# A change to a kernel

A Trainium2 kernel in raw Bass. Each change is traced through the code before it is run; then its result is given, and at the end why.

## The inputs

From the reference program:

~~~python
kernel_name = 'mk_recurrent_d1_jaxref_r8_af526f'
_drawn_inputs = setup_inputs
def setup_inputs(seed: int=0):
    np.random.seed(seed)
    _w = jnp.asarray
    def _L0_attn_setup():
        import jax, jax.numpy as jnp
        import numpy as np
        B_SZ, T, D_MODEL, N_STATE = (4, 512, 128, 32)
        D_FF = (int(8 / 3 * D_MODEL) + 7) // 8 * 8
        EPS = 1e-06
        def _rmsnorm(x, w):
            rms = jnp.sqrt(jnp.mean(x * x, axis=-1, keepdims=True) + EPS)
            return x / rms * w
        key = jax.random.key(seed)
        ks = jax.random.split(key, 8)
        return {'x': jax.random.normal(ks[0], (B_SZ, T, D_MODEL), dtype=jnp.float32), 'log_lambda': jax.random.normal(ks[1], (N_STATE,), dtype=jnp.float32) * 0.5 + 3.0, 'B_w': jax.random.normal(ks[2], (N_STATE, D_MODEL), dtype=jnp.float32) / np.sqrt(D_MODEL), 'C_w': jax.random.normal(ks[3], (D_MODEL, N_STATE), dtype=jnp.float32) / np.sqrt(N_STATE), 'D_skip': jnp.zeros((D_MODEL,), dtype=jnp.float32), 'ssm_norm_w': jnp.ones((D_MODEL,), dtype=jnp.float32), 'ffn_norm_w': jnp.ones((D_MODEL,), dtype=jnp.float32), 'w1': jax.random.normal(ks[4], (D_FF, D_MODEL), dtype=jnp.float32) / np.sqrt(D_MODEL), 'w2': jax.random.normal(ks[5], (D_MODEL, D_FF), dtype=jnp.float32) / np.sqrt(D_FF), 'w3': jax.random.normal(ks[6], (D_FF, D_MODEL), dtype=jnp.float32) / np.sqrt(D_MODEL)}
    _L0_attn_in = _L0_attn_setup()
    def _L0_ffn_setup():
        import jax, jax.numpy as jnp
        import numpy as np
        E = 8
        D = 128
        H = 256
        TOP_K = 2
        key = jax.random.key(seed)
        k_x, k_g, k_w1, k_w2 = jax.random.split(key, 4)
        B, S = (4, 256)
        inp = {'input': jax.random.normal(k_x, (B, S, D), dtype=jnp.float32), 'Wg': jax.random.normal(k_g, (D, E), dtype=jnp.float32) * 0.02, 'W1': jax.random.normal(k_w1, (E, D, H), dtype=jnp.float32) * 0.02, 'b1': jnp.zeros((E, H), dtype=jnp.float32), 'W2': jax.random.normal(k_w2, (E, H, D), dtype=jnp.float32) * 0.02, 'b2': jnp.zeros((E, D), dtype=jnp.float32)}
        return inp
    _L0_ffn_in = _L0_ffn_setup()
    _d = {'L0_attn_x': _L0_attn_in['x'], 'L0_attn_log_lambda': _L0_attn_in['log_lambda'], 'L0_attn_B_w': _L0_attn_in['B_w'], 'L0_attn_C_w': _L0_attn_in['C_w'], 'L0_attn_D_skip': _L0_attn_in['D_skip'], 'L0_attn_ssm_norm_w': _L0_attn_in['ssm_norm_w'], 'L0_attn_ffn_norm_w': _L0_attn_in['ffn_norm_w'], 'L0_attn_w1': _L0_attn_in['w1'], 'L0_attn_w2': _L0_attn_in['w2'], 'L0_attn_w3': _L0_attn_in['w3'], 'L0_ffn_Wg': _L0_ffn_in['Wg'], 'L0_ffn_W1': _L0_ffn_in['W1'], 'L0_ffn_b1': _L0_ffn_in['b1'], 'L0_ffn_W2': _L0_ffn_in['W2'], 'L0_ffn_b2': _L0_ffn_in['b2']}
    _x0 = _d['L0_attn_x']
    _d['L0_attn_x'] = jax.random.normal(jax.random.fold_in(jax.random.key(seed), 1), (16, 512, 128), dtype=_x0.dtype)
    del _x0
    return _d
def setup_inputs(seed=0):
    import zlib
    import numpy as np
    out = dict(_drawn_inputs(seed))
    spreads = {'L0_attn_D_skip': (0.0, 0.8),
     'L0_attn_ssm_norm_w': (1.0, 0.6),
     'L0_attn_ffn_norm_w': (1.0, 0.6),
     'L0_ffn_b1': (0.0, 0.313),
     'L0_ffn_b2': (0.0, 0.1)}
    factors = {}
    for name, (base, spread) in spreads.items():
        noise = np.random.default_rng([zlib.crc32(name.encode()), seed]).standard_normal(out[name].shape)
        drawn = base * np.exp(spread * noise) if base else spread * noise
        out[name] = jnp.asarray(drawn.astype(out[name].dtype))
    for name, factor in factors.items():
        out[name] = (out[name] * factor).astype(out[name].dtype)
    return out
~~~

## The kernel

This version passes the check below. Parts that the changes do not touch are left out, as marked.

~~~python
from contextlib import ExitStack
import concourse.bass as bass
from concourse import mybir
P = 128
D = 128
B = 16
T = 512
TT = T // P
TILES = B * TT
QUADS = B // 4
QT = 4 * TT
NS = 32
# ... lines 13 to 23 left out
BLOCK = D + 2
S0, TOKEN = 0, D
X0, S_LO, S_HI = BLOCK, BLOCK + D, BLOCK + D + 1
U0, C_LO, C_HI = 2 * BLOCK, 2 * BLOCK + D, 2 * BLOCK + D + 1
ROW = 3 * BLOCK
IN_W = NS + E
RING = 16
# ... lines 31 to 33 left out
ROOT_ROUNDS = 3
ROOT_STEPS = 1 + 3 * ROOT_ROUNDS
ROOT_GUESS = 1597463007.0
LATE = 2
ON_TIME = B - LATE
# ... lines 39 to 49 left out
def build(nc, x, log_lambda, B_w, C_w, D_skip, ssm_norm_w, ffn_norm_w, w1, w2, w3, Wg, W1, b1, W2, b2, out):
    x_v = x.rearrange("b (p j) d -> b p j d", p=P)
    out_rows = out.rearrange("b t d -> (b t) d")
    with ExitStack() as ctx:
# ... lines 54 to 57 left out
        def sem(name):
            return ctx.enter_context(nc.semaphore(name))
        slots = nc.dram_tensor("slots", [SLOT_TILES * P, ROW], F32)
        rows = sb("rows", [P, TILES, ROW])
# ... lines 62 to 69 left out
        Dw_row = sb("Dw_row", [P, D])
# ... lines 71 to 86 left out
        variances, roots = sb("variances", [P, 2, TILES]), sb("roots", [P, 2, TILES])
        var_rms, var_eps = variances[:, 0], variances[:, 1]
        a_all, rstd = roots[:, 0], roots[:, 1]
        newton = sb("newton", [P, 2 * QT])
        t1, t2 = sb("t1", [P, QT]), sb("t2", [P, QT])
        shift, q, rrms = sb("shift", [P, TILES]), sb("q", [P, TILES]), sb("rrms", [P, TILES])
# ... lines 93 to 141 left out
        def both_of(p):
            at = 2 * RING + 2 * p % RING
            tiles = slice(at, at + len(pair_tiles(p)))
            return rows[:, tiles, D:2 * D], rows[:, tiles, 2 * D:3 * D]
# ... lines 146 to 153 left out
        x_loaded = [sem(f"x{g}_loaded") for g in range(B)]
        small_loaded, in_loaded, ffn_loaded = sem("small_loaded"), sem("in_loaded"), sem("ffn_loaded")
        W1_loaded, b1_loaded, W2_loaded = [sem(f"W1_loaded{k}") for k in range(2)], sem("b1_loaded"), sem("W2_loaded")
        b2_loaded = sem("b2_loaded")
        pad_made, pad_written, scattered = sem("pad_made"), sem("pad_written"), sem("scattered")
        pool_step, ident_made, pool_consts, dve_consts = sem("pool_step"), sem("ident_made"), sem("pool_consts"), sem("dve_consts")
        masks_made, tables_made, tokens_made = sem("masks_made"), sem("tables_made"), sem("tokens_made")
        bw_t, cw_t, in_w_made, C_hi_done, C_lo_done = sem("bw_t"), sem("cw_t"), sem("in_w_made"), sem("C_hi_done"), sem("C_lo_done")
        in_w_summed, in_w_flat_made, gap_scaled = sem("in_w_summed"), sem("in_w_flat_made"), sem("gap_scaled")
        lam_tanh_done, lam_done, Dw_made = sem("lam_tanh_done"), sem("lam_done"), sem("Dw_made")
        ffn_w_t, ffn_hi, ffn_lo, w2T_done = sem("ffn_w_t"), sem("ffn_hi"), sem("ffn_lo"), sem("w2T_done")
        W1_shifted = sem("W1_shifted")
# ... lines 166 to 172 stand in the diff
        bu_t, hs_done, hs_hi_done, hs_lo_done = sem("bu_t"), sem("hs_done"), sem("hs_hi_done"), sem("hs_lo_done")
        rank_mm, rank_read, lean_step = sem("rank_mm"), sem("rank_read"), sem("lean_step")
        v_factor, v_factor_act, v_done, c_mm, x1_done = sem("v_factor"), sem("v_factor_act"), sem("v_done"), sem("c_mm"), sem("x1_done")
        table_step, tile_table, tile_table_t, experts_done = sem("table_step"), sem("tile_table"), sem("tile_table_t"), sem("experts_done")
        page_step, placed, sums_placed = sem("page_step"), sem("placed"), sem("sums_placed")
        sent_early, sums_sent = [sem(f"sent_early{g}") for g in range(ON_TIME, B)], sem("sums_sent")
        squared, msq_done, rz_done, z_pool, z_dve = sem("squared"), sem("msq_done"), sem("rz_done"), sem("z_pool"), sem("z_dve")
        z_t, z_hi_done, z_lo_done = sem("z_t"), sem("z_hi_done"), sem("z_lo_done")
        hid_mm, gate_done, gv_done, ffn_mm, s_done = sem("hid_mm"), sem("gate_done"), sem("gv_done"), sem("ffn_mm"), sem("s_done")
        slots_loaded = [sem(f"slots_loaded{i}") for i in range(RING)]
        sums_loaded = x_loaded
        stored = [sem(f"stored{i}") for i in range(RING)]
        x_t, x_T_done, W1_picked, wide_mm, relu_done, moe_mm = sem("x_t"), sem("x_T_done"), sem("W1_picked"), sem("wide_mm"), sem("relu_done"), sem("moe_mm")
        bias_scaled, bias_mixed, low_done, moe_done = sem("bias_scaled"), sem("bias_mixed"), sem("low_done"), sem("moe_done")
        silu_done, gated_done, out_done = sem("silu_done"), sem("gated_done"), sem("out_done")
        def tiles_of(quad):
            return slice(quad * QT, (quad + 1) * QT)
        def tile(g, j):
            return g * TT + j
# ... lines 192 to 201 left out
                eng.wait_ge(z_dve, g - POOL_ZS + 1)
        SCATTERS = {4: (0, 1), 5: (2,), 6: (4,), 7: (5,), 8: (6,), 9: (7,), 10: (8,), 11: (9, 14), 12: (10, 15), 13: (11,),
                    14: (12,), 15: (13,)}
        MORE_SCATTERS = {5: (3,)}
        FRONT = {0: 6, 2: 8, 3: 10, 4: 12, 6: 14}
        SCAN = {1: 1, 5: 2, 8: 3}
        U_STEPS = {0: (5, 6, 7), 1: (8,), 2: (9,), 3: (10,), 4: (11,), 5: (12, 13), 6: (14,), 7: (15,)}
        FACTOR_STEPS = {1: (8,), 2: (9,), 3: (10,), 4: (11,), 5: (12,), 6: (13,), 7: (14, 15)}
# ... lines 210 to 215 stand in the diff
        @block.sync
        def _(sp):
            def load_x(g):
                sp.dma_start(rows[:, g * TT:(g + 1) * TT, X0:X0 + D], x_v[g]).then_inc(x_loaded[g], 16)
# ... lines 220 to 222 left out
            def load_W1_row0(k):
# ... lines 224 to 226 left out
                sp.dma_start(W1_row0[:], W1[of, 0:1, :].rearrange("e d h -> d e h")
                             .to_broadcast([P, E // 2, H])).then_inc(W1_loaded[k], 16)
# ... lines 229 to 245 left out
            for n in range(0, SLOT_TILES, 13):
                sp.dma_start(slots.ap()[n * P:(n + 13) * P, :].rearrange("(n p) c -> p n c", p=P),
                             pad_row[:].unsqueeze(1).to_broadcast([P, 13, ROW])).then_inc(pad_written, 16)
# ... lines 249 to 251 left out
            sp.dma_start(b2_all, b2.rearrange("(o e) d -> o e d", o=1).to_broadcast([P, E, D])).then_inc(b2_loaded, 16)
# ... lines 253 to 269 left out
        def _(pool):
# ... lines 271 to 279 left out
            nc.gpsimd.iota(rows[:, :, TOKEN:TOKEN + 1].rearrange("p (g j) o -> p g (j o)", j=TT).bitcast(I32),
                           pattern=[[T, B], [1, TT]], base=0, channel_multiplier=TT)
            nc.gpsimd.memset(rows[:, :, TOKEN + 1:TOKEN + 2], 0.0).then_inc(tokens_made, 1)
# ... lines 283 to 287 left out
            at = 0
            for lo in range(E - 1):
                n = E - 1 - lo
                nc.gpsimd.memset(pair_lo[:, at:at + n], float(lo))
                nc.gpsimd.iota(pair_hi_i[:, at:at + n], pattern=[[1, n]], base=lo + 1, channel_multiplier=0)
                made = nc.gpsimd.iota(pair_code_i[:, at:at + n], pattern=[[1, n]], base=E * lo + lo + 1, channel_multiplier=0)
                at += n
# ... lines 295 to 304 stand in the diff
                pool.wait_ge(pool_step, 2)
                pool.wait_ge(var_done, k + 1)
                nc.gpsimd.tensor_tensor(a_all[:, of], var_rms[:, of], minus_half[:], ALU.pow).then_inc(a_done, 1)
                shifts(k)
            def rstd_pow(k):
                of = tiles_of(k)
                pool.wait_ge(var_done, k + 1)
# ... lines 312 to 339 stand in the diff
                of = tiles_of(k)
                pool.wait_ge(tanh_done, k + 1)
                pool.wait_ge(sign_done, k + 1)
                nc.gpsimd.tensor_tensor(lean[:], gap_tanh[:, of], sign[:, of], ALU.mult).then_inc(lean_step, 1)
                pool.wait_ge(lean_step, 2 * k + 1)
                nc.gpsimd.tensor_scalar(rows[:, of, S_LO], lean[:], 0.5, 0.5, ALU.mult, ALU.add)
                nc.gpsimd.tensor_scalar(rows[:, of, S_HI], lean[:], -0.5, 0.5, ALU.mult, ALU.add).then_inc(lean_step, 1)
                pool.wait_ge(lean_step, 2 * k + 2)
                for i in range(2):
                    nc.gpsimd.tensor_tensor(rows[:, of, C_LO + i], rows[:, of, S_LO + i], q[:, of], ALU.mult)
                pool.wait_ge(v_done, 4 * k + 4)
                nc.gpsimd.tensor_copy(rows[:, of, U0], rrms[:, of]).then_inc(row_ends_done, 1)
            def z_scale_factor(first, groups, done):
                of = slice(first * TT, (first + groups) * TT)
                pool.wait_ge(squared, first + groups)
                nc.gpsimd.tensor_scalar(msq[:, of], square_of[:, of], 1.0 / D, RMS_EPS, ALU.mult, ALU.add).then_inc(msq_done, 1)
                pool.wait_ge(msq_done, done + 1)
                nc.gpsimd.tensor_tensor(rz[:, of], msq[:, of], minus_half[:, 0:groups * TT], ALU.pow).then_inc(rz_done, 1)
            def z_scale(g):
                of = slice(g * TT, (g + 1) * TT)
                pool.wait_ge(rz_done, g + 1)
                if g == 1:
                    pool.wait_ge(Dw_made, 1)
                    pool.wait_ge(cw_t, 1)
                if g >= 2:
                    pool.wait_ge(z_t, g - 1)
                nc.gpsimd.tensor_tensor(z[g % 2][:], rows[:, of, S0:S0 + D], rz[:, of].unsqueeze(2).to_broadcast([P, TT, D]),
                                        ALU.mult).then_inc(z_pool, 1)
# ... lines 368 to 370 left out
            def scatter(g):
# ... lines 372 to 376 left out
                for j in range(TT):
                    t = tile(g, j)
                    nc.gpsimd.indirect_dma_start(slots.ap(), bass.IndirectOffsetOnAxis(ap=place_i[:, t:t + 1], axis=0),
                                                 rows[:, t, :], None).then_inc(scattered, 16)
            def scatter_before_sums(g):
                row_ready(g)
                x1_ready(pool, g)
                for j in range(TT):
                    t = tile(g, j)
                    nc.gpsimd.indirect_dma_start(slots.ap(), bass.IndirectOffsetOnAxis(ap=place_i[:, t:t + 1], axis=0),
                                                 rows[:, t, :], None).then_inc(sent_early[g - ON_TIME], 16)
            def scatter_sums(g):
                blocks = slots.ap().rearrange("n (k c) -> (n k) c", c=BLOCK)
                pool.wait_ge(sums_placed, 1)
                for j in range(TT):
                    at = (g - ON_TIME) * TT + j
                    if j == 0:
                        pool.wait_ge(s_done, g + 1)
                    elif g == B - 1 and j == TT // 2:
                        pool.wait_ge(s_done, g + 2)
                    nc.gpsimd.indirect_dma_start(blocks, bass.IndirectOffsetOnAxis(ap=sums_place[:, at:at + 1], axis=0),
# ... lines 398 to 411 stand in the diff
                if i == 0:
                    a_pow(2)
                    rstd_pow(2)
                    norm_scales(2)
                if i == 4:
                    a_pow(3)
                for g in V_STEPS.get(i, ()):
                    if i:
                        v_tiles(g)
# ... lines 421 to 425 left out
                for g in SQUARES.get(i, ()):
                    if g < POOL_ZS:
                        z_scale_factor(g, 1, g)
                if i + 2 < POOL_ZS:
                    z_scale(i + 2)
                if i == 4:
                    rstd_pow(3)
# ... lines 433 to 442 left out
            def gated(t):
                pool.wait_ge(sums_loaded[t % RING], 16 * (t // RING + 2))
                pool.wait_ge(silu_done, t // 2 + 1)
                nc.gpsimd.tensor_tensor(gated_of(t), row_of(t)[:, S0:S0 + D], silu_of(t), ALU.mult).then_inc(gated_done, 1)
# ... lines 447 to 460 left out
        def _(act):
# ... lines 462 to 464 left out
            act.dma_start(D_row, D_skip.rearrange("(o d) -> o d", o=1).to_broadcast([P, D])).then_inc(small_loaded, 16)
            act.dma_start(ssm_row, ssm_norm_w.rearrange("(o d) -> o d", o=1).to_broadcast([P, D])).then_inc(small_loaded, 16)
            act.dma_start(ffn_col[:], ffn_norm_w.rearrange("(d o) -> d o", o=1)).then_inc(small_loaded, 16)
            act.dma_start(Cw_raw.rearrange("d (b n) -> d b n", n=NS), C_w.unsqueeze(1).to_broadcast([D, 4, NS])).then_inc(small_loaded, 16)
            for k in range(4):
                act.dma_start(lam_raw[k * NS:(k + 1) * NS, :], log_lambda.rearrange("(n o) -> n o", o=1)).then_inc(small_loaded, 16)
            act.wait_ge(pool_step, 1)
            nc.scalar.activation(warm[:], ones[:, 0:1], ACT.Silu)
# ... lines 473 to 481 stand in the diff
                made.then_inc(u_act, 1)
            def u_T_copy(g):
                act.wait_ge(u_t, g + 1)
                if g >= 2:
                    act.wait_ge(in_mm, g - 1)
                nc.scalar.activation(u_T[g % 2][:], turns(g)[:], ACT.Copy).then_inc(u_T_done, 1)
            def in_copy(g):
                act.wait_ge(in_mm, g + 1)
                if g >= 8:
# ... lines 491 to 497 stand in the diff
                nc.scalar.activation(logits[:, g % 8 * TT:(g % 8 + 1) * TT, :], sums[:, :, NS:IN_W], ACT.Copy).then_inc(in_copied, 1)
            def v_factors(g):
                act.wait_ge(Dw_made, 1)
                act.wait_ge(q_done, g // 4 + 1)
                for j in range(TT):
                    t = tile(g, j)
                    made = nc.scalar.activation(rows[:, t, S0:S0 + D], Dw_row[:], ACT.Identity, bias=q[:, t:t + 1])
                made.then_inc(v_factor_act, 1)
            def gap_to_tanh(k):
                act.wait_ge(gap_done, k + 1)
                nc.scalar.activation(gap_tanh[:, tiles_of(k)], gap_q[:, tiles_of(k)], ACT.Tanh, scale=0.5).then_inc(tanh_done, 1)
# ... lines 509 to 539 left out
                made.then_inc(C_hi_done, 1)
            u_T_copy(0)
            u_T_copy(1)
# ... lines 543 to 558 stand in the diff
            act.wait_ge(ffn_w_t, 2)
            for c in range(FC):
                n = chunk_rows(c)
# ... lines 562 to 564 left out
            u_T_copy(4)
            square(1)
            u_T_copy(5)
            z_high(0)
            in_copy(4)
            u_tiles(4)
            in_copy(5)
            for i in range(B):
                silu(3 * i)
                silu(3 * i + 1)
                if i in SCAN:
                    hs_high(SCAN[i])
                for g in U_STEPS.get(i, ())[:1]:
                    u_tiles(g)
                if i in FRONT:
# ... lines 580 to 582 left out
                if i in FRONT:
                    in_copy(FRONT[i])
# ... lines 585 to 588 left out
                if i in FRONT:
                    in_copy(FRONT[i] + 1)
# ... lines 591 to 593 left out
                for g in U_STEPS.get(i, ())[1:]:
                    u_tiles(g)
                for g in FACTOR_STEPS.get(i, ()):
# ... lines 597 to 641 left out
        def _(dve):
# ... lines 643 to 651 left out
            def stats(g):
                dve.wait_ge(x_loaded[g], 16)
                for j in range(TT):
                    made = nc.vector.bn_stats(bn[:, tile(g % 8, j), :], rows[:, tile(g, j), X0:X0 + D])
                made.then_inc(stats_done, 1)
            def norm_factors(k):
                of = tiles_of(k)
                sums = [bn[:, tiles_of(k % 2), i] for i in range(6)]
                dve.wait_ge(stats_done, 4 * k + 4)
                nc.vector.tensor_tensor(mean_sum[:], sums[1], sums[4], ALU.add)
                nc.vector.tensor_tensor(mean_gap[:], sums[1], sums[4], ALU.subtract)
                nc.vector.tensor_tensor(square_sum[:], sums[2], sums[5], ALU.add).then_inc(ln_step, 1)
                dve.wait_ge(ln_step, 3 * k + 1)
                nc.vector.scalar_tensor_tensor(gap_square[:], mean_gap[:], 0.25, mean_gap[:], ALU.mult,
                                               ALU.mult).then_inc(ln_step, 1)
                nc.vector.tensor_scalar(minus_mean[:, of], mean_sum[:], -0.5, None, ALU.mult)
                dve.wait_ge(ln_step, 3 * k + 2)
                nc.vector.scalar_tensor_tensor(var[:], square_sum[:], 1.0 / D, gap_square[:], ALU.mult,
                                               ALU.add).then_inc(ln_step, 1)
                dve.wait_ge(ln_step, 3 * k + 3)
                nc.vector.tensor_scalar(var_eps[:, of], var[:], LN_EPS, None, ALU.add)
                nc.vector.tensor_scalar(var_rms[:, of], var[:], 1.0 + RMS_EPS, RMS_EPS * LN_EPS, ALU.mult,
                                        ALU.add).then_inc(var_done, 1)
            def reciprocal_roots(at, of, work, step, before):
                nc.vector.tensor_scalar(at.bitcast(I32), of.bitcast(I32), -0.5, ROOT_GUESS, ALU.mult, ALU.add).then_inc(step, 1)
                for r in range(ROOT_ROUNDS):
                    done = before + 1 + 3 * r
                    dve.wait_ge(step, done)
                    nc.vector.tensor_tensor(work, at, of, ALU.mult).then_inc(step, 1)
                    dve.wait_ge(step, done + 1)
# ... lines 682 to 690 stand in the diff
                dve.wait_ge(squared, first + 2)
# ... lines 692 to 704 stand in the diff
                sums = inps(g)[:, 0:TT * IN_W].rearrange("p (j c) -> p j c", c=IN_W)
                scales = a_all[:, g * TT:(g + 1) * TT].unsqueeze(2)
                nc.vector.tensor_tensor(bu_tok[:, 0, :, g % 4, :], sums[:, :, 0:NS], scales.to_broadcast([P, TT, NS]), ALU.mult)
                nc.vector.tensor_tensor(logits[:, g * TT:(g + 1) * TT, :], sums[:, :, NS:IN_W], scales.to_broadcast([P, TT, E]),
                                        ALU.mult).then_inc(in_copied, 1)
            def route(g):
                dve.wait_ge(in_copied, g + 1)
                if g % 4 == 0 and g:
                    dve.wait_ge(route_step, 3 * (g // 4) - 1)
                for j in range(TT):
                    made = nc.vector.max(top[:, g % 4 * TT + j, :], logits[:, g % 8 * TT + j, :])
                made.then_inc(topped, 1)
                dve.wait_ge(topped, g + 1)
                for j in range(TT):
                    made = nc.vector.max_index(top_i[:, g % 4 * TT + j, :], top[:, g % 4 * TT + j, :], logits[:, g % 8 * TT + j, :])
                made.then_inc(routed, 1)
            def route_gap(k):
# ... lines 722 to 726 left out
                dve.wait_ge(q_done, k + 1)
                if k:
                    nc.vector.tensor_tensor(gap[:], gap[:], a_all[:, tiles_of(k)], ALU.mult).then_inc(gap_scaled, 1)
                    dve.wait_ge(gap_scaled, k)
                nc.vector.tensor_tensor(gap_q[:, tiles_of(k)], gap[:], q[:, tiles_of(k)], ALU.mult).then_inc(gap_done, 1)
# ... lines 732 to 734 left out
            def route_hot(k):
                dve.wait_ge(route_step, 3 * k + 2)
                dve.wait_ge(tables_made, 3)
                nc.vector.scalar_tensor_tensor(code[:, tiles_of(k)], e_low[:], float(E), e_high[:], ALU.mult, ALU.add).then_inc(route_step, 1)
                nc.vector.tensor_scalar(sign[:, tiles_of(k)], first_low[:], 2.0, -1.0, ALU.mult, ALU.add).then_inc(sign_done, 1)
# ... lines 740 to 742 left out
                nc.vector.tensor_tensor(one_hot[:, 0:QT, :], code[:, tiles_of(k)].unsqueeze(2).to_broadcast([P, QT, PAIRS]),
                                        pair_code[:].unsqueeze(1).to_broadcast([P, QT, PAIRS]), ALU.is_equal).then_inc(hot_done, 1)
            def rank_rows(k):
# ... lines 746 to 751 left out
                nc.vector.tensor_tensor(row_in[:], blocks, from_row[:].unsqueeze(1).to_broadcast([P, QT, PAIRS]),
                                        ALU.add).then_inc(rank_read, 1)
            def page_counting(k):
                step = STEPS * k
                dve.wait_ge(rank_read, k + 1)
                nc.vector.tensor_scalar(total_i[:], carry[:, k + 1, :], float(P - 1), None, ALU.add).then_inc(page_step, 1)
# ... lines 758 to 765 left out
                nc.vector.tensor_tensor_scan(page_ends[:, k, :], ones[:, 0:PAIRS + 1], page_counts[:, k, :], 0.0, ALU.mult,
                                             ALU.add).then_inc(page_step, 1)
                dve.wait_ge(page_step, step + 5)
                nc.vector.tensor_tensor(jump[:], page_ends[:, k, 0:PAIRS], last_end[:], ALU.subtract).then_inc(page_step, 1)
            def places(k):
# ... lines 771 to 775 left out
                nc.vector.tensor_tensor(row_in[:], row_in[:], after_free[:], ALU.add).then_inc(page_step, 1)
                dve.wait_ge(page_step, step + 8)
                nc.vector.tensor_tensor(row_in[:], row_in[:], one_hot[:, 0:QT, :].bitcast(F32), ALU.mult).then_inc(page_step, 1)
                dve.wait_ge(page_step, step + 9)
                nc.vector.tensor_reduce(place[:, tiles_of(k)], row_in[:], AX.X, ALU.add).then_inc(page_step, 1)
                dve.wait_ge(page_step, step + 10)
                nc.vector.tensor_copy(place_i[:, tiles_of(k)], place[:, tiles_of(k)]).then_inc(placed, 1)
# ... lines 783 to 793 left out
            def scan(k):
                dve.wait_ge(bu_t, k + 1)
                dve.wait_ge(lam_done, 1)
                nc.vector.tensor_tensor_scan(hs[:], lam[:, 0:1].to_broadcast([P, T]), state[:], 0.0, ALU.mult,
                                             ALU.add).then_inc(hs_done, 1)
            def hs_low(k):
                dve.wait_ge(hs_hi_done, k + 1)
# ... lines 801 to 808 stand in the diff
            def z_scale(g):
                of = slice(g * TT, (g + 1) * TT)
                dve.wait_ge(late_step, (ROOT_STEPS + 1) * ((g - POOL_ZS) // 2 + 1))
                dve.wait_ge(z_t, g - 1)
                nc.vector.tensor_tensor(z[g % 2][:], rows[:, of, S0:S0 + D], rz[:, of].unsqueeze(2).to_broadcast([P, TT, D]),
                                        ALU.mult).then_inc(z_dve, 1)
            def z_low(g):
                dve.wait_ge(z_hi_done, g + 1)
                nc.vector.tensor_tensor(z_lo[g % 2][:], turn[:], z_hi[g % 2][:].bitcast(F32), ALU.subtract).then_inc(z_lo_done, 1)
# ... lines 818 to 823 left out
            def second_residual(g):
                at = rows[:, g * TT:(g + 1) * TT, S0:S0 + D]
# ... lines 826 to 828 left out
                nc.vector.tensor_tensor(at, ffn[:].rearrange("p (j d) -> p j d", d=D), at, ALU.add).then_inc(s_done, 1)
            def second_residual_of_half(g, k):
                half = slice(k * TT // 2, (k + 1) * TT // 2)
                at = rows[:, g * TT:(g + 1) * TT, S0:S0 + D][:, half]
                dve.wait_ge(ffn_mm, g + 1 + k)
                dve.wait_ge(sent_early[g - ON_TIME], TT * 16)
                nc.vector.tensor_tensor(at, (state, ffn)[k][:].rearrange("p (j d) -> p j d", d=D)[:, half], at, ALU.add).then_inc(s_done, 1)
# ... lines 836 to 839 left out
            def tile_table_of_pairs():
# ... lines 841 to 844 left out
                nc.vector.tensor_reduce(pair_of[:], passed_ends.rearrange(entries), AX.X, ALU.add).then_inc(table_step, 1)
# ... lines 846 to 848 left out
                nc.vector.tensor_tensor(pick_lo, pair_hot, pair_lo[:].unsqueeze(1).to_broadcast([P, QUADS, PAIRS]), ALU.mult)
                nc.vector.tensor_tensor(pick_hi, pair_hot, pair_hi[:].unsqueeze(1).to_broadcast([P, QUADS, PAIRS]),
                                        ALU.mult).then_inc(table_step, 1)
                dve.wait_ge(table_step, 4)
                nc.vector.tensor_reduce(tile_lo[:], pick_lo.rearrange(entries), AX.X, ALU.add)
                nc.vector.tensor_reduce(tile_hi[:], pick_hi.rearrange(entries), AX.X, ALU.add).then_inc(tile_table, 1)
# ... lines 855 to 860 left out
            stats(0)
            stats(1)
# ... lines 863 to 865 left out
            stats(2)
            dve.wait_ge(in_w_made, 1)
            dve.wait_ge(in_w_summed, 1)
# ... lines 869 to 887 stand in the diff
                made = nc.vector.tensor_tensor(C_lo[k * NS:(k + 1) * NS, k, :], hid[1][k * NS:(k + 1) * NS, 0:D],
                                               C_hi[k * NS:(k + 1) * NS, k, :].bitcast(F32), ALU.subtract)
# ... lines 890 to 917 stand in the diff
                gate_value(3 * i)
                if i in (7, 9, 11, 13):
                    late_z_factors((7, 9, 11, 13).index(i))
                if i in SCAN:
                    scan(SCAN[i])
                if i - 1 in SCAN:
                    residual(SCAN[i - 1], 2)
                if POOL_ZS <= i + 1 < B:
                    z_scale(i + 1)
                gate_value(3 * i + 1)
                if i in SCAN:
                    hs_low(SCAN[i])
                if i - 1 in SCAN:
# ... lines 931 to 936 stand in the diff
                    page_counting((2, 4, 7, 10).index(i))
                if i == 3:
                    places(0)
                if i == 6:
                    next_pages(1)
                    route(11)
# ... lines 943 to 947 left out
                if i + 1 < B:
                    z_low(i + 1)
                if i:
                    second_residual(i - 1)
                if i in SCAN:
                    residual(SCAN[i], 0)
                if i == 0:
                    route(2)
                if i == 1:
                    stats(14)
                    stats(15)
                if i == 2:
                    route(5)
# ... lines 961 to 963 left out
                if i == 4:
                    route(8)
                if i == 5:
                    route(10)
# ... lines 968 to 970 left out
                if i == 7:
                    route(13)
                if i == 10:
                    W1_shift(1)
                gate_value(3 * i + 2)
                if i in SCAN:
                    residual(SCAN[i], 1)
# ... lines 978 to 987 stand in the diff
                if i == 3:
                    next_pages(0)
                    norm_factors(3)
                if i == 4:
                    route(9)
                if i == 5:
                    places(1)
                if i == 6:
                    route(12)
                if i == 7:
                    places(2)
                if i == 8:
                    route(14)
                    route(15)
# ... lines 1002 to 1019 left out
            def bias_second(t, of):
                dve.wait_ge(bias_scaled, t + 1)
                nc.vector.scalar_tensor_tensor(bias_of(t), b2_all[:, bass.ds(of[1], 1), :].rearrange("p o d -> p (o d)"),
                                               row_of(t)[:, S_HI:S_HI + 1], bias_of(t), ALU.mult, ALU.add).then_inc(bias_mixed, 1)
            def add_low(t):
                dve.wait_ge(moe_mm, t + 1)
                dve.wait_ge(bias_mixed, t + 1)
                nc.vector.scalar_tensor_tensor(moe_of(t), moe[t % 2][:, 0:D], row_of(t)[:, C_LO:C_LO + 1], bias_of(t),
                                               ALU.mult, ALU.add).then_inc(low_done, 1)
            def add_high(t):
                dve.wait_ge(low_done, t + 1)
                nc.vector.scalar_tensor_tensor(moe_of(t), moe[t % 2][:, D:2 * D], row_of(t)[:, C_HI:C_HI + 1], moe_of(t),
                                               ALU.mult, ALU.add).then_inc(moe_done, 1)
            def add_x(t):
                dve.wait_ge(gated_done, t + 1)
                nc.vector.tensor_tensor(out_of(t), gated_of(t), row_of(t)[:, X0:X0 + D], ALU.add).then_inc(out_done, 1)
# ... lines 1036 to 1058 left out
        def _(pe):
# ... lines 1060 to 1063 left out
            def u_transpose(g):
                if g == 2 or g == 3:
                    pe.wait_ge(u_T_done, g - 1)
                if g >= 4:
                    pe.wait_ge(u_T_done, g)
# ... lines 1069 to 1073 left out
                made.then_inc(u_t, 1)
            def in_product(g):
                pe.wait_ge(u_T_done, g + 1)
                if g == 2 or g == 3:
                    pe.wait_ge(in_copied, g - 1)
                if g >= 4:
                    pe.wait_ge(in_copied, g)
                for j in range(TT):
                    at = j * IN_W
                    made = pe.matmul(inps(g)[:, at:at + IN_W], u_T[g % 2][:, j * P:(j + 1) * P], in_w_flat[:], start=True, stop=True)
                made.then_inc(in_mm, 1)
            def bu_transpose(k):
                pe.wait_ge(in_copied, 4 * k + 4)
                pe.wait_ge(u_T_done, 14 if k == 2 else 4 * k + 4)
# ... lines 1088 to 1165 left out
            in_product(2)
            in_product(3)
# ... lines 1168 to 1175 left out
            u_transpose(4)
            u_transpose(5)
            in_product(4)
            pe.wait_ge(ffn_lo, 2)
            pe.wait_ge(w2T_done, 1)
            z_transpose(0)
            in_product(5)
            for i in range(B):
                hidden(i, 0)
                if i in SCAN:
                    bu_transpose(SCAN[i])
                if i - 1 in SCAN:
                    state_output(SCAN[i - 1], 2)
                hidden(i, 1)
                if i - 1 in SCAN:
# ... lines 1191 to 1199 left out
                if i in FRONT:
                    in_product(FRONT[i])
# ... lines 1202 to 1205 left out
                if i in FRONT:
                    in_product(FRONT[i] + 1)
# ... lines 1208 to 1287 left out
~~~

## The check

Each version is built for the chip and then run in the instruction-level simulator with its race detector on. The run must end, and the outputs must be finite and agree with the reference within bounds. A version can fail by a data race, a semaphore race, a deadlock, NaN or inf, wrong values, a read of memory that it has not written, or a refusal by the build. The simulator fills memory that was never written with NaN and refuses most reads of bytes that still belong to an earlier tile.

## Change 1, to the kernel above

~~~diff
--- before.py
+++ after.py
@@ -166,7 +166,7 @@
         stats_done, ln_step, var_done = sem("stats_done"), sem("ln_step"), sem("var_done")
         a_done, rstd_done, shift_done, q_step, q_done = sem("a_done"), sem("rstd_done"), sem("shift_done"), sem("q_step"), sem("q_done")
         first_roots, late_step = sem("first_roots"), sem("late_step")
-        u_act, u_dve, u_t, u_T_done = sem("u_act"), sem("u_dve"), sem("u_t"), sem("u_T_done")
+        first_u_act, first_u_dve, u_act, u_t, u_T_done = sem("first_u_act"), sem("first_u_dve"), sem("u_act"), sem("u_t"), sem("u_T_done")
         in_mm, in_copied, topped, routed = sem("in_mm"), sem("in_copied"), sem("topped"), sem("routed")
         route_step, gap_done, tanh_done, sign_done, hot_done = sem("route_step"), sem("gap_done"), sem("tanh_done"), sem("sign_done"), sem("hot_done")
         row_ends_done = sem("row_ends_done")
@@ -210,6 +210,8 @@
         V_STEPS = {0: (4, 5, 6, 7), 2: (8,), 3: (9,), 4: (10,), 5: (11,), 6: (12,), 7: (13,), 8: (14, 15)}
         SQUARES = {0: (2,), 1: (3,), 2: (4,), 3: (5,), 4: (6,), 5: (7,), 6: (8, 9), 7: (10,), 8: (11,), 9: (12, 13), 10: (14,), 11: (15,)}
         RANK_STEPS = {1: 0, 3: 1, 6: 2, 9: 3}
+        def across(at, k, j):
+            return at.rearrange("p (g j) c -> p g j c", j=TT)[:, 4 * k:4 * k + 4, j]
         def x1_ready(eng, g):
             eng.wait_ge(x1_done, (g // 4 + 1) * TT)
         block = ctx.enter_context(nc.Block())
@@ -295,10 +297,10 @@
             made.then_inc(masks_made, 1)
             def shifts(k):
                 of = tiles_of(k)
-                if k:
-                    pool.wait_ge(a_done, k)
+                if k < 2:
+                    pool.wait_ge(first_roots, ROOT_STEPS * (k + 1))
                 else:
-                    pool.wait_ge(first_roots, ROOT_STEPS)
+                    pool.wait_ge(a_done, k - 1)
                 nc.gpsimd.tensor_tensor(shift[:, of], minus_mean[:, of], a_all[:, of], ALU.mult).then_inc(shift_done, 1)
             def a_pow(k):
                 of = tiles_of(k)
@@ -312,28 +314,36 @@
                 nc.gpsimd.tensor_tensor(rstd[:, of], var_eps[:, of], minus_half[:], ALU.pow).then_inc(rstd_done, 1)
             def norm_scales(k):
                 of = tiles_of(k)
-                if k:
-                    pool.wait_ge(rstd_done, k)
+                if k >= 2:
+                    pool.wait_ge(rstd_done, k - 1)
                 nc.gpsimd.tensor_tensor(t1[:], var_eps[:, of], rstd[:, of], ALU.mult)
                 nc.gpsimd.tensor_tensor(t2[:], var_rms[:, of], a_all[:, of], ALU.mult).then_inc(q_step, 1)
                 pool.wait_ge(q_step, k + 1)
                 nc.gpsimd.tensor_tensor(rrms[:, of], a_all[:, of], t1[:], ALU.mult)
                 nc.gpsimd.tensor_tensor(q[:, of], rstd[:, of], t2[:], ALU.mult).then_inc(q_done, 1)
+            def first_v(j):
+                at = across(rows[:, :, S0:S0 + D], 0, j)
+                pool.wait_ge(first_u_act if j < TT // 2 else first_u_dve, j % 2 + 1)
+                if j < TT // 2:
+                    pool.wait_ge(Dw_made, 1)
+                    pool.wait_ge(q_done, 1)
+                    nc.gpsimd.tensor_tensor(at, Dw_row[:].unsqueeze(1).to_broadcast([P, 4, D]),
+                                            across(q[:].unsqueeze(2), 0, j).to_broadcast([P, 4, D]), ALU.add).then_inc(v_factor, 1)
+                    pool.wait_ge(v_factor, j + 1)
+                else:
+                    pool.wait_ge(v_factor_act, j - 1)
+                nc.gpsimd.tensor_tensor(at, at, across(rows[:, :, U0:U0 + D], 0, j), ALU.mult).then_inc(v_done, 1)
             def v_tiles(g):
-                pool.wait_ge(u_act, g + 1)
-                pool.wait_ge(u_dve, min(g, 3) + 1)
+                pool.wait_ge(u_act, g - 3)
                 of = slice(g * TT, (g + 1) * TT)
-                if g == 0 or 4 <= g < 8:
+                if g < 8:
                     pool.wait_ge(Dw_made, 1)
-                    pool.wait_ge(q_done, g // 4 + 1)
+                    pool.wait_ge(q_done, 2)
                     nc.gpsimd.tensor_tensor(rows[:, of, S0:S0 + D], Dw_row[:].unsqueeze(1).to_broadcast([P, TT, D]),
                                             q[:, of].unsqueeze(2).to_broadcast([P, TT, D]), ALU.add).then_inc(v_factor, 1)
-                if 0 < g < 4:
-                    pool.wait_ge(v_factor_act, g)
-                elif g >= 8:
-                    pool.wait_ge(v_factor_act, g - 4)
+                    pool.wait_ge(v_factor, g - 1)
                 else:
-                    pool.wait_ge(v_factor, 1 if g == 0 else g - 2)
+                    pool.wait_ge(v_factor_act, g - 5)
                 nc.gpsimd.tensor_tensor(rows[:, of, S0:S0 + D], rows[:, of, S0:S0 + D], rows[:, of, U0:U0 + D],
                                         ALU.mult).then_inc(v_done, 1)
             def row_ends(k):
@@ -398,14 +408,14 @@
                                                  rows[:, tile(g, j), 0:BLOCK], None).then_inc(sums_sent, 16)
             shifts(0)
             norm_scales(0)
-            for g in range(4):
-                v_tiles(g)
-            a_pow(1)
-            for g in range(2):
-                z_scale_factor(g, 1, g)
-                z_scale(g)
-            rstd_pow(1)
+            for j in range(TT):
+                first_v(j)
+            z_scale_factor(0, 1, 0)
+            z_scale(0)
+            shifts(1)
             norm_scales(1)
+            z_scale_factor(1, 1, 1)
+            z_scale(1)
             for i in range(B):
                 if i == 0:
                     v_tiles(4)
@@ -473,9 +483,23 @@
             nc.scalar.activation(ones_r[:], ones[:], ACT.Copy)
             act.wait_ge(pool_consts, 1)
             nc.scalar.activation(below[:], below_raw, ACT.Copy).then_inc(tables_made, 1)
+            def first_u(j):
+                act.wait_ge(shift_done, 1)
+                for g in range(4):
+                    t = tile(g, j)
+                    made = nc.scalar.activation(rows[:, t, U0:U0 + D], rows[:, t, X0:X0 + D], ACT.Identity,
+                                                bias=shift[:, t:t + 1], scale=a_all[:, t:t + 1])
+                made.then_inc(first_u_act, 1)
+            def first_v_factors(j):
+                act.wait_ge(Dw_made, 1)
+                act.wait_ge(q_done, 1)
+                for g in range(4):
+                    t = tile(g, j)
+                    made = nc.scalar.activation(rows[:, t, S0:S0 + D], Dw_row[:], ACT.Identity, bias=q[:, t:t + 1])
+                made.then_inc(v_factor_act, 1)
             def u_tiles(g):
                 act.wait_ge(shift_done, g // 4 + 1)
-                for j in range(TT // 2 if g < 4 else TT):
+                for j in range(TT):
                     t = tile(g, j)
                     made = nc.scalar.activation(rows[:, t, U0:U0 + D], rows[:, t, X0:X0 + D], ACT.Identity,
                                                 bias=shift[:, t:t + 1], scale=a_all[:, t:t + 1])
@@ -491,7 +515,10 @@
                     act.wait_ge(bu_t, g // 4 - 1)
                     act.wait_ge(routed, g - 7)
                 sums = inps(g)[:, 0:TT * IN_W].rearrange("p (j c) -> p j c", c=IN_W)
-                act.wait_ge(a_done, g // 4)
+                if g < 8:
+                    act.wait_ge(first_roots, 2 * ROOT_STEPS)
+                else:
+                    act.wait_ge(a_done, g // 4 - 1)
                 for j in range(TT):
                     t = tile(g, j)
                     nc.scalar.activation(bu_tok[:, g // 4 % 2, j, g % 4, :], sums[:, j, 0:NS], ACT.Copy, scale=a_all[:, t:t + 1])
@@ -543,16 +570,13 @@
             u_T_copy(2)
             act.wait_ge(small_loaded, 16 * 8)
             nc.scalar.activation(lam_tanh[:], lam_raw[:], ACT.Tanh, scale=0.5).then_inc(lam_tanh_done, 1)
-            u_tiles(0)
+            first_u(0)
             u_T_copy(3)
-            u_tiles(1)
+            first_u(1)
             C_high()
-            v_factors(1)
-            u_tiles(2)
+            first_v_factors(2)
             hs_high(0)
-            v_factors(2)
-            u_tiles(3)
-            v_factors(3)
+            first_v_factors(3)
             act.wait_ge(ffn_w_t, 1)
             for i in range(2):
                 nc.scalar.activation(w13T_hi[i][:], hid[2 + i][:, 0:FF], ACT.Copy, scale=ffn_col[:, 0:1]).then_inc(ffn_hi, 1)
@@ -682,9 +706,11 @@
                     nc.vector.scalar_tensor_tensor(work, work, -0.5, at, ALU.mult, ALU.mult).then_inc(step, 1)
                     dve.wait_ge(step, done + 2)
                     nc.vector.scalar_tensor_tensor(at, work, 1.5, at, ALU.add, ALU.mult).then_inc(step, 1)
-            def norm_roots():
-                dve.wait_ge(var_done, 1)
-                reciprocal_roots(roots[:, :, 0:QT], variances[:, :, 0:QT], newton[:].rearrange("p (i t) -> p i t", i=2), first_roots, 0)
+            def norm_roots(k):
+                of = tiles_of(k)
+                dve.wait_ge(var_done, k + 1)
+                reciprocal_roots(roots[:, :, of], variances[:, :, of], newton[:].rearrange("p (i t) -> p i t", i=2), first_roots,
+                                 ROOT_STEPS * k)
             def late_z_factors(n):
                 first = POOL_ZS + 2 * n
                 of = slice(first * TT, (first + 2) * TT)
@@ -692,13 +718,13 @@
                 nc.vector.tensor_scalar(msq[:, of], square_of[:, of], 1.0 / D, RMS_EPS, ALU.mult, ALU.add).then_inc(late_step, 1)
                 dve.wait_ge(late_step, (ROOT_STEPS + 1) * n + 1)
                 reciprocal_roots(rz[:, of], msq[:, of], newton[:, 0:2 * TT], late_step, (ROOT_STEPS + 1) * n + 1)
-            def u_tiles(g):
+            def first_u(j):
                 dve.wait_ge(shift_done, 1)
-                for j in range(TT // 2, TT):
+                for g in range(4):
                     t = tile(g, j)
                     made = nc.vector.tensor_scalar(rows[:, t, U0:U0 + D], rows[:, t, X0:X0 + D],
                                                    a_all[:, t:t + 1], shift[:, t:t + 1], ALU.mult, ALU.add)
-                made.then_inc(u_dve, 1)
+                made.then_inc(first_u_dve, 1)
             def in_copy(g):
                 dve.wait_ge(in_mm, g + 1)
                 dve.wait_ge(first_roots, ROOT_STEPS)
@@ -801,8 +827,10 @@
                 nc.vector.tensor_tensor(hs_lo[:].rearrange(BY_TILE, p=P), hs[:].rearrange(BY_TIME, j=TT),
                                         hs_hi[:].bitcast(F32).rearrange(BY_TILE, p=P), ALU.subtract).then_inc(hs_lo_done, 1)
             def residual(k, j):
-                at = rows[:].rearrange("p (g j) c -> p g j c", j=TT)[:, 4 * k:4 * k + 4, j, S0:S0 + D]
-                if j == 0:
+                at = across(rows[:, :, S0:S0 + D], k, j)
+                if k == 0:
+                    dve.wait_ge(v_done, j + 1)
+                elif j == 0:
                     dve.wait_ge(v_done, 4 * k + 4)
                 dve.wait_ge(c_mm, 4 * k + j + 1)
                 nc.vector.tensor_tensor(at, states(k, j)[:].rearrange("p (g d) -> p g d", d=D), at, ALU.add).then_inc(x1_done, 1)
@@ -869,19 +897,17 @@
             nc.vector.scalar_tensor_tensor(in_w_flat[:], hid[1][:, 0:IN_W], -1.0 / D, in_w[:], ALU.mult, ALU.add).then_inc(in_w_flat_made, 1)
             stats(3)
             norm_factors(0)
-            norm_roots()
+            norm_roots(0)
             in_copy(0)
             in_copy(1)
-            u_tiles(0)
             dve.wait_ge(small_loaded, 16 * 8)
             nc.vector.tensor_tensor(Dw_row[:], D_row, ssm_row, ALU.mult).then_inc(Dw_made, 1)
-            u_tiles(1)
+            first_u(2)
             in_copy(2)
-            u_tiles(2)
             dve.wait_ge(lam_tanh_done, 1)
             nc.vector.tensor_scalar(lam[:], lam_tanh[:], 0.5, 0.5, ALU.mult, ALU.add).then_inc(lam_done, 1)
             in_copy(3)
-            u_tiles(3)
+            first_u(3)
             scan(0)
             dve.wait_ge(C_hi_done, 1)
             for k in range(4):
@@ -890,28 +916,28 @@
             made.then_inc(C_lo_done, 1)
             hs_low(0)
             stats(4)
+            residual(0, 0)
             stats(5)
-            residual(0, 0)
+            residual(0, 1)
             stats(6)
-            residual(0, 1)
+            residual(0, 2)
             stats(7)
-            residual(0, 2)
+            residual(0, 3)
             norm_factors(1)
-            residual(0, 3)
+            norm_roots(1)
             for i in range(2):
                 dve.wait_ge(ffn_hi, i + 1)
                 nc.vector.scalar_tensor_tensor(w13T_lo[i][:], hid[2 + i][:, 0:FF], ffn_col[:, 0:1], w13T_hi[i][:].bitcast(F32),
                                                ALU.mult, ALU.subtract).then_inc(ffn_lo, 1)
+            z_low(0)
             dve.wait_ge(masks_made, 1)
             nc.vector.tensor_copy(pair_code[:], pair_code_i)
             nc.vector.tensor_copy(pair_hi[:], pair_hi_i)
             nc.vector.tensor_copy(entry_no[:], entry_no_i)
             nc.vector.tensor_copy(tile_no[:], tile_no_i[:]).then_inc(tables_made, 2)
             route(0)
-            z_low(0)
-            for g in range(8, 12):
-                stats(g)
-            norm_factors(2)
+            stats(8)
+            stats(9)
             for i in range(B):
                 if i - 1 in RANK_STEPS:
                     rank_rows(RANK_STEPS[i - 1])
@@ -931,6 +957,8 @@
                     residual(SCAN[i - 1], 3)
                 if i == 0:
                     route(1)
+                    stats(10)
+                    stats(11)
                 if i == 1:
                     route_hot(0)
                 if i in (2, 4, 7, 10):
@@ -978,10 +1006,11 @@
                 if i == 0:
                     route(3)
                     route_gap(0)
+                if i == 1:
+                    route(4)
+                    norm_factors(2)
                     stats(12)
                     stats(13)
-                if i == 1:
-                    route(4)
                 if i == 2:
                     route(6)
                     route(7)
~~~

### Trace

1. Hunks in order.
 - Semaphores: `u_dve` goes; `first_u_act` and `first_u_dve` come.
 - `across` is a view taking tile j of four groups.
 - Pool `shifts`: k < 2 waits on `first_roots`, otherwise on `a_done` k-1.
 - Pool `norm_scales`: `rstd_done` k-1 for k >= 2. `first_v(j)` is new. `v_tiles` is for g >= 4.
 - Pool order: `a_pow(1)` and `rstd_pow(1)` go, `shifts(1)` comes.
 - ACT: `first_u` and `first_v_factors` are new; `u_tiles` covers all TT tiles; `in_copy` has a new wait; the prologue order changes.
 - DVE: `norm_roots(k)`, `first_u(j)`, `residual` waits by j when k == 0.
 - DVE order: `norm_roots(1)` added, `z_low(0)` earlier, `stats(8..13)` spread over the start of the loop, `norm_factors(2)` moved from before the loop to the end of i == 1.

2. `first_roots` counts. ROOT_STEPS = 1 + 3*3 = 10. `norm_roots(0)` passes `before` 0 and increments to 10. `norm_roots(1)` passes 10: the guess gives 11, rounds r = 0, 1, 2 wait for 11..13, 14..16, 17..19, and the last increment gives 20. `shifts(0)` waits for 10, `shifts(1)` for 20, ACT `in_copy(4..7)` for 20. Each wait needs exactly the intended increments, all from DVE. `newton` is overwritten only after the wait for step 11, which comes after step 10. Counts agree.

3. `a_done` and `rstd_done`. Only `a_pow(2)` and `a_pow(3)` remain, so `a_done` reaches 1 and 2. `shifts(2)` waits for 1 and `shifts(3)` for 2; `in_copy(8)` waits for 8//4-1 = 1, `in_copy(12)` for 2. `norm_scales(2)` waits for `rstd_done` 1. `norm_scales(1)` has no wait on `rstd_done`, but `shifts(1)` just before it waits for root step 20, the last write of both halves of `roots`. This holds.

4. `minus_half`: is it read by `z_scale_factor(0, 1, 0)` with no `pool_step` 2 wait ahead, now that `a_pow(1)` is gone? Pool has by then passed `pool.wait_ge(q_step, 1)`, an increment of a Pool instruction issued after the constants. The Trainium skill's GPSIMD page says an instruction completes when all eight cores are done, and that ScalarE, VectorE and GpSimd queues are FIFO; each core has therefore finished its earlier share. Closed by that wait.

5. `first_v`. j = 0 and 1 wait for `first_u_act` 1 and 2; j = 2 and 3 wait for `first_u_dve` 1 and 2. ACT produces `first_u(0)`, `first_u(1)`, DVE `first_u(2)`, `first_u(3)`. `v_factor` waits are 1 and 2. `v_factor_act` waits for j = 2, 3 are 1 and 2, from `first_v_factors(2)` and `(3)`. `v_done` counts 1..4, and `residual(0, j)` waits for j+1, its own tile column. The shape is [P, 4, D] on both inputs, SBUF only, so legal for Pool.

6. `v_tiles`. g = 4 waits for `u_act` 1, which ACT `u_tiles(4)` now raises first; g = 15 waits for 12. `v_factor`: g = 4 gives its third increment and waits for 3; g = 7 waits for 6. `v_factor_act`: two from the prologue, so g = 8 waits for 3, the first of `v_factors(8)`. g = 15 waits for 10. Consistent.

7. Prologue progress. Pool `z_scale(0)` needs `squared` 1, hence the DVE residuals of quad 0, which need only `first_v`. `shifts(1)` then needs `norm_roots(1)`, issued on DVE right after `residual(0, 3)` and `norm_factors(1)`. DVE `z_low(0)` needs `z_high(0)`, hence PE `z_transpose(0)`, which sits behind `ffn_lo` 2; DVE raises that before `z_low(0)`. ACT `square(1)` precedes `in_copy(4)`, so Pool `z_scale_factor(1, 1, 1)` is fed. No cycle is visible before the loop.

8. `bn` slots. `stats(8..11)` fill the slots of groups 0..3. At i == 1 `stats(14)` and `stats(15)` come before `norm_factors(2)`, writing slots 6 and 7, while `norm_factors(2)` reads `tiles_of(0)`, slots 0..3. `stats_done` is already 14 against a wait of 12. `norm_factors(1)` has read slots 4..7 earlier on the same queue, and its own `ln_step` waits cover those reads. The slots are right.

9. Does the late `norm_factors(2)` keep Pool from something DVE needs first? `var_done` is incremented once per `norm_factors` call, so value 3 comes only from `norm_factors(2)`.
 - Pool at i = 0, unchanged lines: `if i == 0:` then `a_pow(2)`, whose body holds `pool.wait_ge(var_done, k + 1)`, that is 3. Later in the same trip: `if i + 2 < POOL_ZS:` `z_scale(i + 2)`, that is `z_scale(2)`.
 - POOL_ZS is not printed. `late_z_factors` runs for n = 0..3 with `first = POOL_ZS + 2 * n` and two groups each, and groups end at 16, which gives POOL_ZS = 8. So `z_scale(2)` belongs to Pool, behind the wait.
 - DVE at i = 1: `gate_value(3)`, `gate_value(4)`, then `if i + 1 < B:` `z_low(i + 1)`, that is `z_low(2)`, with `dve.wait_ge(z_hi_done, g + 1)`, that is 3. Only after that, past `gate_value(3 * i + 2)`, come `route(4)` and `norm_factors(2)`.

10. Following `z_hi_done` 3 back. It is the third `z_high`, on ACT, of `turn` for group 2. That data comes from the transpose of `z[0]` for group 2, written by Pool's `z_scale(2)` and announced as `z_pool` 3. The bodies of `z_high` and `z_transpose` are left out, but the printed helper around `eng.wait_ge(z_dve, g - POOL_ZS + 1)` and the counts of `z_pool` show z handed over by count. Could `z_hi_done` reach 3 without it? Only if a transpose ran on z that nobody had yet written, which the passing version cannot do.

11. The cycle: Pool stands in `a_pow(2)` for `var_done` 3; DVE stands in `z_low(2)` for `z_hi_done` 3; ACT and PE stand for group 2's z; Pool's `z_scale(2)` is queued behind `a_pow(2)`. Queues issue in program order, so no engine passes its own wait. Before the change `norm_factors(2)` ran ahead of the DVE loop, so `var_done` 3 was free of the loop. At i = 0 DVE asks only for `z_low(1)`, fed by the pre-loop `z_scale(1)`, so the run gets as far as i = 1 and stops there.

12. Weighing. The counts, slots and operands in steps 2 to 8 hold. The cycle of step 11 does not depend on timing. The forecast is that the run hangs in the second trip of the main loop, with DVE waiting for `z_hi_done` and Pool for `var_done`, before any output is written.

Verdict before the run: it deadlocks (chance of passing: 4 in 100).

### Result

The version deadlocked.

~~~text
DeadlockException: Deadlock detected!
simulate(): machine quiescent with 55 timeline(s) still parked — deadlock:
  core 0 I-1684: parked on SemWait { wait: SyncWait { sync_type: semaphore, id: 155, ant_name: Some("shift_done"), wait_mode: sem_ge_imm, wait_value: Some(3), wait_reg: None }, receive_overhead_ns: 8 }
  core 0 I-443: parked on SemWait { wait: SyncWait { sync_type: semaphore, id: 152, ant_name: Some("var_done"), wait_mode: sem_ge_imm, wait_value: Some(3), wait_reg: None }, receive_overhead_ns: 35 }
[cut]
~~~

## Trying a fix

Step 11 found it: the parked `var_done` 3 is Pool's wait in `a_pow(2)`, and `shift_done` 3 is the wait of `u_tiles(8)`, behind `shifts(2)`. The rest is cut. `norm_factors(2)` must precede DVE's `z_low(2)`; directly after `stats(11)` its input is complete.

~~~diff
--- before.py
+++ after.py
@@ -960,4 +960,5 @@
                     stats(10)
                     stats(11)
+                    norm_factors(2)
                 if i == 1:
                     route_hot(0)
@@ -1009,5 +1010,4 @@
                 if i == 1:
                     route(4)
-                    norm_factors(2)
                     stats(12)
                     stats(13)
~~~

DVE now raises `var_done` 3 in trip 0, ahead of `z_low(1)` and `z_low(2)`, so Pool leaves `a_pow(2)` without help from trip 1. `stats_done` is exactly 12 there, the slots for groups 8 to 11 are filled, and calls stay in order. The remaining risk is a second fault hidden by the hang, in the left-out loop lines or in the new prologue order; the printed counts agree, so passing is likely. Chance of passing: 85 in 100.

The patched version passed the check.

The run confirms that the hang is gone and that no other fault stops the check; the patched version was not run on a chip. The patch cures the fault. It gives up the place of `norm_factors(2)` beside `route(4)`; the rest of the change stays. The cause's "must precede DVE's `z_low(2)`" holds only while Pool's order is kept: moving Pool's and ACT's waits behind what DVE needs was also open.

## Why change 1 failed

The deciding rule comes from the code: each value has one producer, and that producer is queued behind a result that its own consumer has still to let through. Before the change `norm_factors(2)` ran ahead of the DVE loop, so Pool's wait in trip 0 depended on nothing inside the loop. The Trainium skill's page on debugging hangs lists unsatisfiable semaphore waits as a cause of hangs, so a chip should hang too (not run).

The trace in hindsight. The forecast was right, and step 9 decided it. Step 11 says "ACT and PE stand for group 2's z". For ACT this is false: in trip 1 it reaches `u_tiles(8)`, whose wait is `shift_done` 3, as the message shows; the trace missed this second arm. Step 1 says "`stats(8..13)` spread over the start of the loop", but `stats(8)` and `stats(9)` stay before the loop; only 10 to 13 are in it. Step 10 rested on left-out bodies of `z_high` and the z transpose, and step 9 inferred POOL_ZS = 8. Step 7 says the residuals of quad 0 "need only `first_v`"; `residual` also holds `dve.wait_ge(c_mm, 4 * k + j + 1)`, which did no harm here. Step 4 credits the FIFO queues to the GPSIMD page; the PSUM page states them. The failing run settles Pool's wait, and DVE's wait for `z_hi_done` is not in the printed part of its message. The patched version passed with only `norm_factors(2)` moved, which bears out the cycle through that call.

To carry over. When a producer is moved later on one engine's queue, find every wait for its count on the other engines, and check that nothing queued behind such a wait is needed, directly or through another engine's queue, by instructions ahead of the producer's new place.
